# Spectral image filter followed by a top-two mixture-of-experts feed-forward layer

A Trainium2 kernel in raw Bass, and a series of changes to it. Each change is traced through the code, then its result is given.

The kernel filters the images through matmuls with Hartley tables and per-bin gains, normalises the result, and routes each token to two of 16 experts. Tokens are handled as `HALVES` = 2 halves of `HT` = 32 tiles. For each tile the vector engine builds one-hot matrices in a ring of `HOTS` = 4, the tensor engine sorts the tokens with them, and the scalar engine copies the sorted rows out for GpSimd to scatter to DRAM. The expert loop runs `up`, `gate`, `product`, `down` and `y_out` over groups of four blocks, after which `gather`, `weigh`, `high_part`, `low_part`, `back_to_tokens` and `add_tiles` gather, weight and sum the outputs per token. Every engine has its own program, and explicit semaphore counts order all shared SBUF and PSUM buffers.

## The inputs

The reference program's inputs, by name, type and shape:

~~~text
x: float32 [8, 64, 32, 32]
L0_conv_w_in: float32 [16, 64]
L0_conv_w_out: float32 [64, 16]
L0_conv_bin_weights: float32 [16, 8, 3]
L0_ffn_gate_w: float32 [64, 16]
L0_ffn_gate_b: float32 [16]
L0_ffn_w1: float32 [16, 64, 128]
L0_ffn_w2: float32 [16, 64, 128]
L0_ffn_w3: float32 [16, 128, 64]
~~~

## The kernel

This version passes the check below. Parts that the changes do not touch are left out, as marked.

~~~python
from contextlib import ExitStack
import numpy as np
import concourse.bass as bass
from concourse import mybir
F32 = mybir.dt.float32
F16 = mybir.dt.float16
BF16 = mybir.dt.bfloat16
I32 = mybir.dt.int32
U16 = mybir.dt.uint16
ALU = mybir.AluOpType
ACT = mybir.ActivationFunctionType
AX_X = mybir.AxisListType.X
B, C, H, W = 8, 64, 32, 32
M = 16
N_ANGLES, RADIUS_WIDTH, OVERLAP = 8, 8, 1.5
N_RADII = max(H // 2, W // 2) // RADIUS_WIDTH + 1
AR = N_ANGLES * N_RADII
E, HID = 16, 128
P = 128
G = B // 2
PIX = H * W
COLS = G * PIX
BLK = 512
NBLK = COLS // BLK
QUADS, KT, QPIX = 4, 2, PIX // 4
TILES = COLS * 2 // P
HT = TILES // 2
BT = TILES // NBLK
PTILES = TILES // 2
TOKW = P + 2 * M + 2
HALVES = 2
GRP = 4
TGROUPS = (2 * P + E * (GRP - 1)) // GRP
TSLOTS = TGROUPS * GRP
GBLK = P // GRP
QUAD = 4
SLOT_BLOCKS = -(-((HT * TGROUPS + E * (GBLK - 1)) // GBLK) // QUAD) * QUAD
NQ = SLOT_BLOCKS // QUAD
OCT = 8
OCTETS = -(-SLOT_BLOCKS // OCT)
X_GROUPS = SLOT_BLOCKS * GBLK + HT * TGROUPS
OROWS = OCT * P
EPS_CONV_LN, EPS_FFN_LN, EPS_MAG = 1e-6, 1e-5, 1e-8
SQRT_MIN = 2.0 ** -116
WSCALE = 64.0
HSCALE = 8.0
FAR = 1e30
MEANS_AT = 4
ROUND = 2.0 ** 23
EC = P // HT
CHUNKS = E // EC
BELOW_AT = 0
IOTA_AT = BELOW_AT + P
LOCAL_AT = IOTA_AT + TSLOTS
WIDTH = (E + EC * (CHUNKS - 1) + 1) * HT
GLOBAL_AT = LOCAL_AT + WIDTH
SIZE_AT = GLOBAL_AT + WIDTH
STEP_AT = SIZE_AT + E + EC * (CHUNKS - 1)
END_AT = STEP_AT + E + 1
SPARE_AT = END_AT + E
PERM = SPARE_AT + HT
HOTS = 4
SORT_RING = 8
SORT_PAIR = (6, 7)
HOTT_BANK, WLOC_BANK, Y_BANK, XT_BANK = 3, 5, 4, 6
OWNERS_AFTER, ROUTE_AFTER, PLACES_AFTER = 4, 14, 26
UPFRONT, SORT_STEPS = 8, 12
XG_RING, YS_RING, YL_RING = 4, 8, 8
SPLIT_RING = 4
ACC_BANKS, HOTT_TAIL, OUT_BANKS = (5, 7), (0, 1), (2, 3)
RET_START, RET_STEPS, BACK_LAG = 3, 16, 3
ADD_LAG = 6
TURN = 4
OUT_AT = {2: 0, 5: 1, 8: 2, 11: 3, 15: 4, 23: 5, 31: 6}
SLOT_GROUPS = SLOT_BLOCKS * GBLK
EXPERT = 4 * HID + 2 * C
FETCH_AHEAD = 2
WT_SCALE = 1024.0
DOWN_LAG = 2
RING = 4
def hartley_tables():
    xy = np.arange(QPIX)
    x, y = xy // 16, xy % 16
    out = []
    for sign in (1.0, -1.0):
        t = np.empty((QPIX, 4, QPIX))
# ... lines 87 to 93 left out
    tile = lambda t: np.ascontiguousarray(t.reshape(KT, P, 4, QPIX).transpose(1, 0, 2, 3).reshape(P, -1).astype(np.float32))
    return tile(fwd), tile(neg), tile(inv)
def bin_table():
    f = np.float32
# ... lines 98 to 115 left out
def constant_tile():
    eye = np.eye(P)
    mean = np.kron(np.eye(2), np.full((C, C), 1.0 / C))
    rev = np.broadcast_to((E - np.arange(E))[None, :, None], (P, E, HT)).reshape(P, -1)
    lane = np.arange(P)[:, None]
    return np.ascontiguousarray(np.concatenate([eye, eye - mean, mean, rev, lane, GRP * lane], 1).astype(np.float32))
# ... lines 122 to 136 left out
def build(nc, x, w_in, w_out, bin_w, gate_w, gate_b, w1, w2, w3, t_const, t_perm, t_fwd, t_neg, t_inv, t_bins, out):
    ctx = ExitStack()
    with ctx:
        def sb(name, shape, dt=F32):
            return ctx.enter_context(nc.sbuf_tensor(name, shape, dt))
        def sem(name):
            return ctx.enter_context(nc.semaphore(name))
# ... lines 144 to 176 left out
        gate_b_all = sb("gate_b_all", [P, E])
        w_raw = sb("w_raw", [P, E * (2 * HID + C)])
        w1_raw = w_raw[:, 0:E * HID].rearrange("p (e n) -> p e n", e=E)
        w2_raw = w_raw[:, E * HID:2 * E * HID].rearrange("p (e n) -> p e n", e=E)
        w3_raw = w_raw[:, 2 * E * HID:E * (2 * HID + C)].rearrange("p (e n) -> p e n", e=E)
        w_raw16 = w_raw[:, :].bitcast(F16)
        xg = w_raw16[:, 0:XG_RING * OROWS].rearrange("p (o n) -> p o n", n=OROWS)
        w_all = sb("w_all", [P, E, EXPERT], U16)
        w1_hi, w1_lo, w2_hi, w2_lo = (w_all[:, :, a * HID:(a + 1) * HID].bitcast(F16) for a in range(4))
        w3_all = w_all[:, :, 4 * HID:].bitcast(F32)
        xs = sb("xs", [P, COLS])
        scratch = sb("scratch", [P, 4, 2, BLK])
        xq = scratch[:, :, :, :].rearrange("p a b n -> p (a b n)")
        ct = sb("ct", [P, PTILES, TOKW])
        ssq1, std1, rstd1, rstd1_1 = (sb(n, [P, TILES]) for n in ("ssq1", "std1", "rstd1", "rstd1_1"))
        half_b = sb("half_b", [P, BLK])
        fold1 = sb("fold1", [P, 2, 2, QPIX])
        power = sb("power", [P, 2, 2, BLK])
        work = sb("work", [P, 5, 2 * BLK])
        pw, pwc, mag, gain = (work[:, a, :].rearrange("p (k n) -> p k n", k=2) for a in range(4))
        fold2 = work[:, 4, :].rearrange("p (c n) -> p c n", c=4)
        fetched_w = work[:, :, :].rearrange("p a n -> p (a n)").bitcast(U16).rearrange("p (r n) -> p r n", n=EXPERT)
        proj = pw[:, :, :].rearrange("p a (u r) -> p (a u) r", r=2 * M)
        rmag, passed, guard, small = (scratch[:, k, :, :] for k in range(4))
        filt = sb("filt", [P, 4, QPIX])
        enh = sb("enh", [P, 4, QPIX])
        cen_sq = sb("cen_sq", [P, 2, BLK])
        ssq = sb("ssq", [P, TILES])
        mean1 = sb("mean1", [P, TILES])
        std_t, rstd_t = sb("std_t", [P, TILES]), sb("rstd_t", [P, TILES])
        tok = sb("tok", [P, 2, BT, C])
        lg, lg2 = (t[:, :, :].rearrange("p k (e t) -> p k e t", e=E) for t in (mag, gain))
        cand = sb("cand", [P, 2, E, HT], BF16)
        chosen = sb("chosen", [P, HALVES, 2, E, HT], F16)
        m1, m2 = sb("m1", [P, 2, HT]), sb("m2", [P, 2, HT])
        top = sb("top", [P, 2, HT], BF16)
        gap, ratio, total = (sb(n, [P, 2, HT]) for n in ("gap", "ratio", "total"))
        wt = sb("wt", [P, 2, 2, HT])
        wt_parts = sb("wt_parts", [P, HALVES, 2, HT, 2], F16)
        w_loc = sb("w_loc", [TGROUPS, HALVES, HT, GRP])
        groups_f, groups = sb("groups_f", [P, HALVES, CHUNKS]), sb("groups", [P, HALVES, CHUNKS], F16)
        nblk_f, nblk = sb("nblk_f", [E, HALVES]), sb("nblk", [E, HALVES], F16)
        block_end = sb("block_end", [E, HALVES])
        past = sb("past", [E, HALVES, SLOT_BLOCKS], F16)
# ... lines 221 to 240 left out
        sorted_x = [nc.dram_tensor(f"sorted_x{k}", (X_GROUPS * GRP, 2 * C), F16).ap() for k in range(HALVES)]
        sorted_y = [nc.dram_tensor(f"sorted_y{k}", (SLOT_BLOCKS * P, C), F32).ap() for k in range(HALVES)]
        banks = [ctx.enter_context(nc.psum_tensor(f"banks{i}", [P, 2, BLK], F32)) for i in range(4)]
# ... lines 244 to 250 left out
        id16_set, bw_set = sem("id16_set"), sem("bw_set")
        wraw_done, whi_done, wsplit = sem("wraw_done"), sem("whi_done"), sem("wsplit")
        gate_set = sem("gate_set")
        in_tables, rev_set, in_centre, centre_set, wide_set, w_ps, w_set = (sem(n) for n in ("in_tables", "rev_set", "in_centre", "centre_set", "wide_set", "w_ps", "w_set"))
# ... lines 255 to 263 left out
            sem(n) for n in ("cen_ps", "cen_done", "censq_done", "ssq_done", "stdt_done", "rstdt_done"))
        tok_done, hi_done, lo_done, xp_ps, xp_done = (sem(n) for n in ("tok_done", "hi_done", "lo_done", "xp_ps", "xp_done"))
        lg_done, lg_out, gap_done, ratio_done, wt_done = (sem(n) for n in ("lg_done", "lg_out", "gap_done", "ratio_done", "wt_done"))
        in_perm = sem("in_perm")
        chosen_done, counts_ps, groups_done, sizes_ps, nblk_done, local_ps, local_done, addr_ps, addr_done = (
            sem(n) for n in ("chosen_done", "counts_ps", "groups_done", "sizes_ps", "nblk_done", "local_ps", "local_done", "addr_ps",
                             "addr_done"))
        past_done, owner_ps, owner_done = (sem(n) for n in ("past_done", "owner_ps", "owner_done"))
        hot_done, sort_ps, sorted_done = (sem(n) for n in ("hot_done", "sort_ps", "sorted_done"))
        wloc_ps, wloc_done, hott_ps, hott_done = (sem(n) for n in ("wloc_ps", "wloc_done", "hott_ps", "hott_done"))
        scattered = [sem(f"scattered{r}") for r in range(SORT_RING)]
        in_xg = [sem(f"in_xg{o}") for o in range(XG_RING)]
        xt_ps, xt_done, h1_done, h2_done, silu_done, hid_done, y_ps, y_done, fetched = (
            sem(n) for n in ("xt_ps", "xt_done", "h1_done", "h2_done", "silu_done", "hid_done", "y_ps", "y_done", "fetched"))
        y_stored = [sem(f"y_stored{r}") for r in range(YS_RING)]
        gathered = [sem(f"gathered{r}") for r in range(YL_RING)]
        yw_done, yhi_done, ylo_done, back_ps, added = (sem(n) for n in ("yw_done", "yhi_done", "ylo_done", "back_ps", "added"))
        out_ps, res_done = sem("out_ps"), sem("res_done")
        stored = [sem(f"stored{r}") for r in range(2)]
        x_v = x.rearrange("(g h) c a b -> (h c) g (a b)", h=2)
        out_v = out.rearrange("(g h) c a b -> (h c) g (a b)", h=2)
        x_img = xs[:, :].rearrange("p (n k x q y) -> p n k q x y", n=NBLK, k=KT, q=2, y=16)
        ct_cen = ct[:, :, 0:P].rearrange("p u (h c) -> p u h c", h=2)
        weight_parts = ((w1_raw, w1_hi, w1_lo), (w2_raw, w2_hi, w2_lo))
        def mean_cols(t):
            return t.rearrange("p (h c) -> p h c", h=2)[:, :, 0]
        def per_tile(t, width):
            return t.rearrange("p (u h) -> p u h", h=2).unsqueeze(3).to_broadcast([P, t.shape[-1] // 2, 2, width])
        def blocks_of(o):
            return min(OCT, SLOT_BLOCKS - OCT * o)
        def quads_through(n):
            return NQ * (n // OCTETS) + min(2 * (n % OCTETS) + 2, NQ)
        def tiles_in(i, first, steps):
            return range(HT * (i - first) // steps, HT * (i - first + 1) // steps) if first <= i < first + steps else ()
        def sorts_in(i):
            left = HT - UPFRONT
            return range(HT + UPFRONT + left * i // SORT_STEPS, HT + UPFRONT + left * (i + 1) // SORT_STEPS) if i < SORT_STEPS else ()
        block = ctx.enter_context(nc.Block())
        @block.sync
        def _(sp):
# ... lines 304 to 321 left out
            def store(n):
                sp.wait_ge(res_done, n + 1)
                sp.dma_start(out_v[:, n // 2, (n % 2) * BLK:(n % 2 + 1) * BLK], res[:, n % 2, :]).then_inc(stored[n % 2], 16)
            sp.wait_ge(zeros_set, 1)
            for k in range(HALVES):
                sp.dma_start(sorted_x[k][0:SLOT_BLOCKS * P, :].rearrange("(p a b) c -> p a (b c)", p=P, b=QUAD),
                             zeros[:, :].unsqueeze(1).to_broadcast([P, NQ, QUAD * P])).then_inc(padded, 16)
            sp.wait_ge(wsplit, 3)
            def load(n):
                k, o = n // OCTETS, n % OCTETS
                w = blocks_of(o) * P
                if o == 0:
                    for r in range(SORT_RING):
                        sp.wait_ge(scattered[r], 16 * (k + 1) * HT // SORT_RING)
                if n >= XG_RING:
                    sp.wait_ge(xt_ps, n - XG_RING + 1)
                sp.dma_start(xg[:, n % XG_RING, 0:w].rearrange("p (h n) -> p h n", n=GRP * P),
                             sorted_x[k][o * OROWS:o * OROWS + w, :].rearrange("(h p s) c -> p h (s c)", p=P, s=GRP)).then_inc(in_xg[n % XG_RING], 16)
            def store_y(q):
                k, i = q // NQ, q % NQ
                rows = sorted_y[k][i * BLK:(i + 1) * BLK, :].rearrange("(b g s) c -> s g b c", b=QUAD, s=GRP)
                sp.wait_ge(y_done, q + 1)
                for s in range(GRP):
                    sp.dma_start(rows[s], ys[q % YS_RING][s * GBLK:(s + 1) * GBLK, :].rearrange("g (b c) -> g b c", b=QUAD)).then_inc(y_stored[q % YS_RING], 16)
            for n in range(XG_RING):
                load(n)
# ... lines 348 to 358 left out
        def _(act):
            loaded = []
            def load_table(func):
                loaded.append(func)
                nc.scalar.activation(warm[:, len(loaded) - 1:len(loaded)], eps_conv[:, :], func)
# ... lines 364 to 368 left out
            def squares(n):
                if n >= 2:
                    act.wait_ge(ssq1_done, n - 1)
                for k in range(2):
                    act.wait_ge(ct_ps, 2 * n + k + 1)
                    nc.scalar.activation(cen_sq[:, n % 2, k * 2 * P:(k + 1) * 2 * P].rearrange("p (u n) -> p u n", u=2),
                                         bank[(2 * n + k) % 6][:, 0:2 * TOKW].rearrange("p (u n) -> p u n", u=2)[:, :, 0:P],
                                         ACT.Square).then_inc(sq_done, 1)
# ... lines 377 to 396 left out
            def high_weights(n):
                raw, hi, _ = weight_parts[n]
                act.wait_ge((in_w1, in_w2)[n], 32)
                nc.scalar.activation(raw, raw, ACT.Copy, scale=WSCALE).then_inc(wraw_done, 1)
                act.wait_ge(wraw_done, n + 1)
                nc.scalar.copy(hi, raw).then_inc(whi_done, 1)
# ... lines 403 to 405 left out
            def powers(k):
                act.wait_ge(dft_done, k + 1)
                nc.scalar.activation(power[:, k, 0, :], bank[k][:, :], ACT.Square)
                nc.scalar.activation(power[:, k, 1, :], bank[2 + k][:, :], ACT.Square).then_inc(pow_a, 1)
            def log_power(k):
                act.wait_ge(pow_sum, k + 1)
                nc.scalar.activation(mag[:, k, :], pwc[:, k, :], ACT.Ln, scale=0.5).then_inc(ln_done, 1)
            def inverse_magnitude(k):
                act.wait_ge(ln_done, k + 1)
                nc.scalar.activation(rmag[:, k, :], mag[:, k, :], ACT.Exp, scale=-0.5).then_inc(mag_done, 1)
# ... lines 416 to 424 left out
            for k in range(2):
                act.wait_ge(filt_tp, k + 1)
                nc.scalar.copy(filt_t[:, 2 * k:2 * k + 2, :, :], bank[4 + k][:, :].rearrange("p (c k n) -> p c k n", c=2, k=KT)).then_inc(filt_to, 1)
                if k == 0:
                    act.wait_ge(in_w3, 16)
                    nc.scalar.activation(w3_all, w3_raw, ACT.Copy, scale=WSCALE).then_inc(wsplit, 1)
            load_table(ACT.Sqrt)
            act.wait_ge(inv_done, 1)
            nc.scalar.copy(half_b[:, :], bank[0][:, :]).then_inc(even_out, 1)
            def high(n):
                act.wait_ge(tok_done, n + 1)
                nc.scalar.copy(parts[:, BT * n:BT * (n + 1), 0, :], tok[:, n % 2, :, :]).then_inc(hi_done, 1)
            def transposed_out(n):
                act.wait_ge(xp_ps, n + 1)
                if n >= 2:
                    act.wait_ge(lg_done, n - 1)
                nc.scalar.copy(xp[:, n % 2, :], bank[4 + n % 2].bitcast(F16)).then_inc(xp_done, 1)
            for n in range(NBLK + 3):
                if n < NBLK:
# ... lines 444 to 456 left out
            def gap_exponential(k):
                act.wait_ge(gap_done, k + 1)
                nc.scalar.activation(ratio[:, k, :], gap[:, k, :], ACT.Exp).then_inc(ratio_done, 1)
            def sorted_out(n):
                act.wait_ge(sort_ps, n + 1)
                if n >= SORT_RING:
                    act.wait_ge(scattered[n % SORT_RING], 16 * (n // SORT_RING))
                nc.scalar.copy(sorted_t[n % SORT_RING], bank[SORT_PAIR[n % 2] if n < HT else SORT_PAIR[1]][0:TGROUPS, :]).then_inc(sorted_done, 1)
            def hott_out(n):
                act.wait_ge(hott_ps, n + 1)
                if n >= HT:
                    act.wait_ge(back_ps, n - HT + 1)
                nc.scalar.copy(hott[n % HT].rearrange("g s t -> g (s t)"),
                               bank[HOTT_TAIL[n % 2] if n >= HT else HOTT_BANK][0:TGROUPS, :]).then_inc(hott_done, 1)
            load_table(ACT.Exp)
            gap_exponential(0)
            act.wait_ge(wsplit, 3)
            for t in range(HT):
                sorted_out(t)
# ... lines 476 to 481 left out
            def tokens_out(n):
                w = blocks_of(n % OCTETS) * P
                act.wait_ge(xt_ps, n + 1)
                if n >= 2:
                    act.wait_ge(h2_done, quads_through(n - 2))
                nc.scalar.copy(xt[:, n % 2, 0:w], bank[XT_BANK].bitcast(F16)[:, 0:w]).then_inc(xt_done, 1)
            def gate(q):
                act.wait_ge(h1_done, q + 1)
                if q >= 2:
                    act.wait_ge(hid_done, q - 1)
                nc.scalar.activation(gated[:, q % 2, :], bank[q % 2], ACT.Silu, scale=1.0 / WSCALE).then_inc(silu_done, 1)
            def y_out(q):
                act.wait_ge(y_ps, q + 1)
                if q >= YS_RING:
                    act.wait_ge(y_stored[q % YS_RING], 16 * GRP * (q // YS_RING))
                nc.scalar.activation(ys[q % YS_RING], bank[Y_BANK][:, 0:QUAD * C], ACT.Copy, scale=1.0 / (WSCALE * HSCALE * WT_SCALE)).then_inc(y_done, 1)
            def high_part(m):
                act.wait_ge(yw_done, m + 1)
                if m >= SPLIT_RING:
                    act.wait_ge(back_ps, m - SPLIT_RING + 1)
                nc.scalar.copy(y_parts[m % SPLIT_RING][:, :, 0, :], yw[m % 2]).then_inc(yhi_done, 1)
            def result(n):
                act.wait_ge(out_ps, n + 1)
                if n >= 2:
                    act.wait_ge(stored[n % 2], 16 * (n // 2))
                nc.scalar.copy(res[:, n % 2, :].rearrange("p (k x q y) -> p k q x y", k=KT, q=2, y=16),
                               bank[OUT_BANKS[n % 2]].rearrange("p (k q x y) -> p k q x y", k=KT, q=2, y=16)).then_inc(res_done, 1)
# ... lines 509 to 533 left out
        def _(pe):
            def keep_warm(count, spare):
                for _ in range(count):
                    nc.tensor.matmul(spare, centre, xs[:, 0:BLK], start=True, stop=True)
            pe.wait_ge(in_centre, 16)
            pe.wait_ge(in_win, 16 * 2)
            nc.tensor.matmul(bank[7][:, 0:2 * M], centre, w_in_bd[:, :], start=True, stop=True).then_inc(w_ps, 1)
            pe.wait_ge(centre_set, 1)
            pe.wait_ge(w_set, 1)
# ... lines 543 to 551 left out
            pe.wait_ge(w_set, 1)
            nc.tensor.matmul(bank[7][:, 0:2 * P], w_out_all[:, :], cst[:, P:3 * P], start=True, stop=True).then_inc(w_ps, 1)
            pe.wait_ge(bw_set, 1)
            pe.wait_ge(in_bins, 16)
# ... lines 556 to 634 left out
            def window(base, c, first, count):
                at = base + (first - EC * c + EC * (CHUNKS - 1)) * HT
                return perm[:, at:at + count * HT]
            def places_for(k):
                pe.wait_ge(chosen_done, k + 1)
                if k:
                    pe.wait_ge(owner_done, k)
                misc = bank[4]
                for c in range(CHUNKS):
# ... lines 644 to 661 left out
                sized = nblk[:, k:k + 1].to_broadcast([E, P])
                nc.tensor.matmul(misc[:, P:P + HT], counted[0], window(GLOBAL_AT, 0, 0, 1), start=True, stop=True)
                nc.tensor.matmul(misc[0:E, 5:6], ends_of, nblk[:, k:k + 1], start=True, stop=True)
                for c in range(CHUNKS):
                    nc.tensor.matmul(bank[2], counted[c], window(GLOBAL_AT, c, 1, E), start=(c == 0), stop=False)
                nc.tensor.matmul(bank[2][:, (E - 1) * HT:E * HT], ones[0:E, :], spare_of, start=False, stop=False)
                nc.tensor.matmul(bank[2], sized, steps_of[:, 1:].unsqueeze(2).to_broadcast([E, E, HT]), start=False, stop=True).then_inc(addr_ps, 1)
            def owners_for(k):
                pe.wait_ge(past_done, k + 1)
                nc.tensor.matmul(bank[4][0:HT, 2 * P:2 * P + SLOT_BLOCKS], ones[0:E, 0:HT], past[:, k, :], start=True, stop=True).then_inc(owner_ps, 1)
            def sort_tile(n):
                k, t = n // HT, n % HT
                pe.wait_ge(hot_done, n + 1)
                if n >= HT:
                    pe.wait_ge(sorted_done, n)
                elif n >= 2:
                    pe.wait_ge(sorted_done, n - 1)
                if n == 1:
                    pe.wait_ge(lg_out, 2)
                dst = bank[SORT_PAIR[n % 2] if n < HT else SORT_PAIR[1]][0:TGROUPS, :]
                for s in range(GRP):
                    for j in range(2):
                        last = nc.tensor.matmul(dst[:, s * P:(s + 1) * P], hots[n % HOTS][:, j, :, s],
                                                parts[:, n, :, :].rearrange("p a c -> p (a c)"), start=(j == 0), stop=(j == 1))
                last.then_inc(sort_ps, 1)
                if t == 0:
                    pe.wait_ge(wt_done, k + 1)
                    if k:
                        pe.wait_ge(wloc_done, k)
                for s in range(GRP):
                    at = 2 * (GRP * t + s)
                    for j in range(2):
                        last = nc.tensor.matmul(bank[WLOC_BANK][0:TGROUPS, at:at + 2], hots[n % HOTS][:, j, :, s], wt_parts[:, k, j, t, :],
                                                start=(j == 0), stop=(j == 1))
                last.then_inc(wloc_ps, 1)
            def turn_hots(n, use):
                pe.wait_ge(hot_done, use + 1)
                if n < HT:
                    if n >= 1:
                        pe.wait_ge(hott_done, n)
                elif n >= HT + 2:
                    pe.wait_ge(hott_done, n - 1)
                dst = bank[HOTT_TAIL[n % 2] if n >= HT else HOTT_BANK][0:TGROUPS, :]
                for s in range(GRP):
                    for j in range(2):
                        last = nc.tensor.matmul(dst[:, s * P:(s + 1) * P], hots[use % HOTS][:, j, :, s], ident16[:, :], start=(j == 0), stop=(j == 1))
                last.then_inc(hott_ps, 1)
            pe.wait_ge(id16_set, 2)
            pe.wait_ge(in_perm, 16)
# ... lines 711 to 720 left out
                sort_tile(HT + n)
            def transpose_tokens(n):
                k, o = n // OCTETS, n % OCTETS
                pe.wait_ge(in_xg[n % XG_RING], 16 * (n // XG_RING + 1))
                if n >= 1:
                    pe.wait_ge(xt_done, n)
                for b in range(blocks_of(o)):
                    last = nc.tensor.transpose(bank[XT_BANK].bitcast(F16)[:, b * P:(b + 1) * P], xg[:, n % XG_RING, b * P:(b + 1) * P], ident16[:, :])
                last.then_inc(xt_ps, 1)
            def weights_of(q, b, a, width):
                return fetched_w[:, (q % RING) * QUAD + b, a * HID:a * HID + width]
            def up(k, i):
                q, n = NQ * k + i, OCTETS * k + i // 2
                if i % 2 == 0:
                    pe.wait_ge(xt_done, n + 1)
                tokens = xt[:, n % 2, (i % 2) * BLK:(i % 2 + 1) * BLK].rearrange("p (s b g) -> p b s g", s=GRP, b=QUAD)
                pe.wait_ge(fetched, q + 1)
                for a, first_bank, out_done, in_use in ((0, 0, h1_done, silu_done), (2, 2, h2_done, hid_done)):
                    if q >= 2:
                        pe.wait_ge(in_use, q - 1)
                    for b in range(QUAD):
                        dst = bank[first_bank + q % 2][:, b * P:(b + 1) * P]
                        nc.tensor.matmul(dst, weights_of(q, b, a, HID).bitcast(F16), tokens[:, b, :, :], start=True, stop=False)
                        last = nc.tensor.matmul(dst, weights_of(q, b, a + 1, HID).bitcast(F16), tokens[:, b, :, :], start=False, stop=True)
                    last.then_inc(out_done, 1)
            def down(q):
                pe.wait_ge(hid_done, q + 1)
                if q >= 1:
                    pe.wait_ge(y_done, q)
                for b in range(QUAD):
                    last = nc.tensor.matmul(bank[Y_BANK][:, b * C:(b + 1) * C], hid[:, q % RING, b * P:(b + 1) * P],
                                            weights_of(q, b, 4, 2 * C).bitcast(F32), start=True, stop=True)
                last.then_inc(y_ps, 1)
            def back_to_tokens(m):
                g = m // TURN
                pe.wait_ge(ylo_done, m + 1)
                pe.wait_ge(hott_done, m + 1)
                if m % TURN == 0 and g >= 2:
                    pe.wait_ge(added, g - 1)
                dst = bank[ACC_BANKS[g % 2]][:, (m % TURN) * P:(m % TURN + 1) * P]
                for s in range(GRP):
                    last = nc.tensor.matmul(dst, hott[m % HT][:, s, :], y_parts[m % SPLIT_RING][:, s, :, :].rearrange("g a c -> g (a c)"),
                                            start=(s == 0), stop=(s == GRP - 1))
                last.then_inc(back_ps, 1)
            def transpose_sums(n):
                pe.wait_ge(added, 2 * (n + 1))
                if n >= 2:
                    pe.wait_ge(res_done, n - 1)
                for u in range(4):
                    last = nc.tensor.transpose(bank[OUT_BANKS[n % 2]][:, u * P:(u + 1) * P], ct[:, 4 * n + u, 0:P], ident)
                last.then_inc(out_ps, 1)
            pe.wait_ge(owner_done, HALVES)
            pe.wait_ge(sorted_done, HT)
            for k in range(HALVES):
                if k:
                    pe.wait_ge(sorted_done, HALVES * HT)
                    pe.wait_ge(wloc_done, HALVES)
                transpose_tokens(OCTETS * k)
                for i in range(NQ + DOWN_LAG):
                    if i % 2 == 0 and i // 2 + 1 < OCTETS:
                        transpose_tokens(OCTETS * k + i // 2 + 1)
                    if i < NQ:
                        up(k, i)
                    if i >= DOWN_LAG:
                        down(NQ * k + i - DOWN_LAG)
                    if k == 0:
                        for n in sorts_in(i):
                            sort_tile(n)
                    else:
                        for m in tiles_in(i, RET_START, RET_STEPS):
                            if m >= BACK_LAG:
                                back_to_tokens(m - BACK_LAG)
            for m in range(HT - BACK_LAG, HT):
                back_to_tokens(m)
            pe.wait_ge(silu_done, HALVES * NQ)
            pe.wait_ge(hid_done, HALVES * NQ)
            for n in range(TURN):
                turn_hots(HT + n, HALVES * HT + n)
# ... lines 799 to 809 left out
        def _(dve):
            own = [0]
            def step(ins):
                own[0] += 1
                ins.then_inc(dve_own, 1)
                dve.wait_ge(dve_own, own[0])
# ... lines 816 to 844 left out
            def over_columns(out_tile):
                pairs = out_tile.rearrange("p (a b) n -> p a b n", a=2)
                nc.vector.tensor_tensor(pairs[:, :, 0, :], fold1[:, :, 0, :], fold1[:, :, 1, :], ALU.add)
                return nc.vector.tensor_tensor(pairs[:, :, 1, :], fold1[:, :, 0, :], fold1[:, :, 1, :], ALU.subtract)
# ... lines 849 to 855 left out
            def power_sum(k):
                dve.wait_ge(pow_a, k + 1)
                step(nc.vector.tensor_tensor(pw[:, k, :], power[:, k, 0, :], power[:, k, 1, :], ALU.add))
                nc.vector.tensor_scalar(pwc[:, k, :], pw[:, k, :], 2 * SQRT_MIN, None, ALU.max).then_inc(pow_sum, 1)
            def pass_through(k):
                dve.wait_ge(gain_out, k + 1)
                nc.vector.tensor_tensor(passed[:, k, :], bank[k][:, :], gain[:, k, :], ALU.mult)
                step(nc.vector.scalar_tensor_tensor(guard[:, k, :], pw[:, k, :], 0.0, gain[:, k, :], ALU.is_equal, ALU.mult))
                step(nc.vector.scalar_tensor_tensor(guard[:, k, :], guard[:, k, :], EPS_MAG, passed[:, k, :], ALU.mult, ALU.add))
            def add_small(k):
                dve.wait_ge(mag_done, k + 1)
                step(nc.vector.scalar_tensor_tensor(small[:, k, :], passed[:, k, :], EPS_MAG, rmag[:, k, :], ALU.mult, ALU.mult))
                nc.vector.tensor_tensor(filt[:, 2 * k:2 * k + 2, :].rearrange("p c n -> p (c n)"), guard[:, k, :], small[:, k, :],
                                        ALU.add).then_inc(filt_done, 1)
# ... lines 870 to 908 left out
            def logits_out(k):
                dve.wait_ge(lg_done, (k + 1) * NBLK // 2)
                nc.vector.scalar_tensor_tensor(lg[:, k, :, :], bank[6 + k][:, :].rearrange("p (t e) -> p e t", e=E), 1.0 / WSCALE,
                                               gate_b_all[:, :].unsqueeze(2).to_broadcast([P, E, HT]), ALU.mult, ALU.add).then_inc(lg_out, 1)
            def route(k):
                def over_experts(t):
                    return t[:, k, :].unsqueeze(1).to_broadcast([P, E, HT])
                def largest_of(t, largest):
                    return nc.vector.tensor_reduce(largest[:, k, :], t[:, k, :, :].rearrange("p e t -> p t e"), AX_X, ALU.max)
                def first_of(onehot, logit, largest):
                    step(nc.vector.tensor_tensor(cand[:, k, :, :], logit[:, k, :, :], over_experts(largest), ALU.is_equal))
                    step(nc.vector.tensor_tensor(cand[:, k, :, :], cand[:, k, :, :], rev_iota[:, :, :], ALU.mult))
                    step(largest_of(cand, top))
                    return nc.vector.tensor_tensor(onehot, cand[:, k, :, :], over_experts(top), ALU.is_equal)
                if k == 0:
                    logits_out(0)
                dve.wait_ge(lg_out, k + 1)
                step(largest_of(lg, m1))
                step(first_of(chosen[:, k, 0, :, :], lg, m1))
# ... lines 928 to 931 left out
            def weights(k):
                dve.wait_ge(ratio_done, k + 1)
                step(nc.vector.tensor_scalar(total[:, k, :], ratio[:, k, :], 1.0, 1.0 / WT_SCALE, ALU.add, ALU.mult))
                step(nc.vector.reciprocal(wt[:, k, 0, :], total[:, k, :]))
                step(nc.vector.tensor_tensor(wt[:, k, 1, :], wt[:, k, 0, :], ratio[:, k, :], ALU.mult))
                step(nc.vector.tensor_copy(wt_parts[:, k, :, :, 0], wt[:, k, :, :]))
                nc.vector.tensor_tensor(wt_parts[:, k, :, :, 1], wt[:, k, :, :], wt_parts[:, k, :, :, 0], ALU.subtract).then_inc(wt_done, 1)
            def rounded_up(out, in_f, count, offset, scale, unit):
                step(nc.vector.tensor_scalar(in_f, count, offset, scale, ALU.add, ALU.mult))
                return nc.vector.tensor_scalar(out, in_f, ROUND * unit, ROUND * unit, ALU.add, ALU.subtract)
            def of_choice(out, table, k):
                step(nc.vector.tensor_tensor(picked, table.rearrange("p (e t) -> p e t", e=E).unsqueeze(1).to_broadcast([P, 2, E, HT]),
                                             chosen[:, k, :, :, :], ALU.mult))
                return nc.vector.tensor_reduce(out, picked.rearrange("p j e t -> p j t e"), AX_X, ALU.add)
# ... lines 946 to 960 left out
            def one_hots(use):
                n = use - HT if use >= HALVES * HT else use
                k, t = n // HT, n % HT
                before = use - HOTS
                if before >= HALVES * HT:
                    dve.wait_ge(hott_ps, before - HT + 1)
                elif before >= HT:
                    dve.wait_ge(wloc_ps, before + 1)
                elif before >= 0:
                    dve.wait_ge(hott_ps, before + 1)
                for j in range(2):
                    last = nc.vector.tensor_scalar(hots[use % HOTS][:, j, :, :].rearrange("p g s -> p (g s)"), slot_iota, local[:, k, j, t:t + 1],
                                                   None, ALU.is_equal)
                last.then_inc(hot_done, 1)
            def slot_weights(k):
                dve.wait_ge(wloc_ps, HT * (k + 1))
                pairs = bank[WLOC_BANK][0:TGROUPS, 0:2 * GRP * HT].rearrange("g (t s a) -> g t s a", s=GRP, a=2)
                nc.vector.tensor_reduce(w_loc[:, k, :, :], pairs, AX_X, ALU.add).then_inc(wloc_done, 1)
            def owners_of(k):
                step(nc.vector.tensor_copy(block_end[:, k:k + 1], bank[4][0:E, 5:6]))
                nc.vector.tensor_scalar(past[:, k, :], slot_iota[0:E, 0:SLOT_BLOCKS], block_end[:, k:k + 1], None, ALU.is_ge).then_inc(past_done, 1)
                dve.wait_ge(owner_ps, k + 1)
                nc.vector.tensor_scalar(owner[:, k, 0:SLOT_BLOCKS], bank[4][0:1, 2 * P:2 * P + SLOT_BLOCKS], float(E - 1), None, ALU.min).then_inc(owner_done, 1)
            def add_mean(n):
                dve.wait_ge(mean1_done, 1)
                nc.vector.tensor_tensor(ct_cen[:, 4 * n:4 * n + 4, :, :], ct_cen[:, 4 * n:4 * n + 4, :, :],
                                        per_tile(mean1[:, BT * n:BT * (n + 1)], C), ALU.add).then_inc(x1t_done, 1)
# ... lines 988 to 999 left out
                    sort_places(1)
                    owners_of(1)
                one_hots(t)
            weights(1)
            for n in range(NBLK):
                add_mean(n)
            slot_weights(0)
            for n in range(UPFRONT):
                one_hots(HT + n)
            regs = [[nc.vector.alloc_register(f"owner{s}_{b}") for b in range(OCT)] for s in range(2)]
            experts = {}
            def fetch(q):
                k, i = q // NQ, q % NQ
                n, o = OCTETS * k + i // 2, i // 2
                if i % 2 == 0:
                    used = regs[n % 2][0:blocks_of(o)]
                    nc.vector.load(used, owner[0:1, k, o * OCT:o * OCT + len(used)])
                    experts[n] = [nc.vector.snap(r, min_val=0, max_val=E - 1) for r in used]
                if q >= RING:
                    dve.wait_ge(y_ps, q - RING + 1)
                for b in range(QUAD):
                    last = nc.vector.tensor_copy(fetched_w[:, (q % RING) * QUAD + b, :],
                                                 w_all[:, bass.ds(experts[n][(i % 2) * QUAD + b], 1), :].rearrange("p o n -> p (o n)"))
                last.then_inc(fetched, 1)
            def product(q):
                dve.wait_ge(silu_done, q + 1)
                dve.wait_ge(h2_done, q + 1)
                if q >= RING:
                    dve.wait_ge(y_ps, q - RING + 1)
                nc.vector.scalar_tensor_tensor(hid[:, q % RING, :], bank[2 + q % 2], HSCALE / WSCALE, gated[:, q % 2, :], ALU.mult, ALU.mult).then_inc(hid_done, 1)
            def weigh(m):
                k, t = m // HT, m % HT
                dve.wait_ge(gathered[m % YL_RING], 16 * (m // YL_RING + 1))
                if m >= 2:
                    dve.wait_ge(ylo_done, m - 1)
                nc.vector.tensor_tensor(yw[m % 2], yl[m % YL_RING].rearrange("g (s c) -> g s c", s=GRP),
                                        w_loc[:, k, t, :].unsqueeze(2).to_broadcast([TGROUPS, GRP, C]), ALU.mult).then_inc(yw_done, 1)
            def low_part(m):
                dve.wait_ge(yw_done, m + 1)
                dve.wait_ge(yhi_done, m + 1)
                nc.vector.tensor_tensor(y_parts[m % SPLIT_RING][:, :, 1, :], yw[m % 2], y_parts[m % SPLIT_RING][:, :, 0, :], ALU.subtract).then_inc(ylo_done, 1)
            def add_tiles(g):
                dve.wait_ge(back_ps, TURN * (g + 1))
                x1 = ct_cen[:, 2 * g:2 * g + 2, :, :]
                parts_of = bank[ACC_BANKS[g % 2]].rearrange("p (u h a c) -> p u h a c", u=2, h=2, a=2)
                step(nc.vector.tensor_tensor(x1, x1, parts_of[:, :, :, 0, :], ALU.add))
                nc.vector.tensor_tensor(x1, x1, parts_of[:, :, :, 1, :], ALU.add).then_inc(added, 1)
            def return_step(m):
                k, t = m // HT, m % HT
                weigh(m)
                if t >= 1:
                    low_part(m - 1)
                if t >= ADD_LAG and (t - ADD_LAG) % TURN == 0:
                    add_tiles(m // TURN - ADD_LAG // TURN)
            def return_end(k):
                low_part(HT * (k + 1) - 1)
                add_tiles((HT * (k + 1)) // TURN - 1)
            dve.wait_ge(wsplit, 3)
            dve.wait_ge(owner_done, HALVES)
            dve.wait_ge(x1t_done, NBLK)
            for q in range(FETCH_AHEAD):
                fetch(q)
            for k in range(HALVES):
                for i in range(NQ):
                    q = NQ * k + i
                    product(q)
                    if q + FETCH_AHEAD < HALVES * NQ:
                        fetch(q + FETCH_AHEAD)
                    if k == 0:
                        for n in sorts_in(i):
                            one_hots(n)
                        if i == SORT_STEPS + 1:
                            slot_weights(1)
                    else:
                        if i == 0:
                            dve.wait_ge(wloc_done, HALVES)
                        for m in tiles_in(i, RET_START, RET_STEPS):
                            return_step(m)
# ... lines 1078 to 1086 left out
        def _(pool):
# ... lines 1088 to 1103 left out
            for n, (raw, hi, lo) in enumerate(weight_parts):
                pool.wait_ge(whi_done, n + 1)
                nc.gpsimd.tensor_tensor(lo, raw, hi, ALU.subtract).then_inc(wsplit, 1)
            for n in range(NBLK):
                pool.wait_ge(hi_done, n + 1)
                nc.gpsimd.tensor_tensor(parts[:, BT * n:BT * (n + 1), 1, :], tok[:, n % 2, :, :], parts[:, BT * n:BT * (n + 1), 0, :],
                                        ALU.subtract).then_inc(lo_done, 1)
            def scatter(n):
                k, t = n // HT, n % HT
                nc.gpsimd.indirect_dma_start(
                    out=sorted_x[k].rearrange("(g s) c -> g (s c)", s=GRP), out_offset=bass.IndirectOffsetOnAxis(ap=addr[:, k, t:t + 1], axis=0),
                    in_=sorted_t[n % SORT_RING], in_offset=None).then_inc(scattered[n % SORT_RING], 16)
            def gather(m):
                k, t = m // HT, m % HT
                nc.gpsimd.indirect_dma_start(
                    out=yl[m % YL_RING], out_offset=None, in_=sorted_y[k].rearrange("(g s) c -> g (s c)", s=GRP),
                    in_offset=bass.IndirectOffsetOnAxis(ap=back[:, k, t:t + 1], axis=0)).then_inc(gathered[m % YL_RING], 16)
            pool.wait_ge(padded, 16 * HALVES)
            for n in range(HALVES * HT):
# ... lines 1123 to 1126 left out
            for m in range(HALVES * HT):
                if m % HT == 0:
                    for r in range(YS_RING):
                        pool.wait_ge(y_stored[r], 16 * GRP * len(range(r, NQ * (m // HT + 1), YS_RING)))
                if m >= YL_RING:
                    pool.wait_ge(yw_done, m - YL_RING + 1)
                gather(m)
_INS = ["x", "L0_conv_w_in", "L0_conv_w_out", "L0_conv_bin_weights", "L0_ffn_gate_w", "L0_ffn_gate_b",
        "L0_ffn_w1", "L0_ffn_w2", "L0_ffn_w3"]
def kernel(**inputs):
# ... lines 1137 to 1147 left out
    for name, a in list(laid_out.items()) + list(tables.items()):
        a = np.ascontiguousarray(a)
        arrays[f"in_{name}"] = a
        args.append(nc.dram_tensor(f"in_{name}", a.shape, mybir.dt.from_np(a.dtype), kind="ExternalInput").ap())
    args.append(nc.dram_tensor("out", (B, C, H, W), F32, kind="ExternalOutput").ap())
# ... lines 1153 to 1156 left out
~~~

## The check

Each version is built for the chip and then run in the instruction-level simulator with its race detector on. The run must end, and the outputs must be finite and agree with the reference within bounds. A version can fail by a data race (a PSUM bank conflict among them), a semaphore race, a deadlock, NaN or inf, wrong values, a read of memory that it has not written, or a refusal by the build. The simulator fills memory that was never written with NaN and refuses most reads of bytes that still belong to an earlier tile.

## Change 1, to the kernel above

~~~diff
--- before.py
+++ after.py
@@ -693,7 +693,8 @@
                     for j in range(2):
                         last = nc.tensor.matmul(bank[WLOC_BANK][0:TGROUPS, at:at + 2], hots[n % HOTS][:, j, :, s], wt_parts[:, k, j, t, :],
                                                 start=(j == 0), stop=(j == 1))
-                last.then_inc(wloc_ps, 1)
+                if t == HT - 1:
+                    last.then_inc(wloc_ps, 1)
             def turn_hots(n, use):
                 pe.wait_ge(hot_done, use + 1)
                 if n < HT:
~~~

The change makes `sort_tile` increment `wloc_ps` only for the last tile of each half instead of for every tile. Two things are to be checked: whether the wait for `HT * (k + 1)` on `wloc_ps` in `slot_weights` is met by the increments issued, and whether the wait for `before + 1` in `one_hots` is reachable and follows the last reads of that `hots` slot.

`slot_weights(k)` opens with `dve.wait_ge(wloc_ps, HT * (k + 1))`. `TILES` is 4096 * 2 / 128 = 64, so `HT` is 32 and k = 0 asks for 32. The increment in `sort_tile` now stands under `if t == HT - 1:`, true only for n = 31 and n = 63. After the whole first half `wloc_ps` holds 1, and 2 is its ceiling.

The circle closes there. The vector engine's program has `slot_weights(0)` ahead of `one_hots(HT + n)`, so `hot_done` stays at 32. `sort_tile(32)` on the tensor engine waits for 33 on `hot_done`, so n = 63 is never sorted. Behind it `sorted_out(32)` waits for `sort_ps` at 33, and `store_y(0)` waits for a `y_done` that no `down` has led to.

In `one_hots`, use = 36 gives `before` = 32, and `dve.wait_ge(wloc_ps, before + 1)` asks for 33 against that ceiling of 2. This is a second unreachable wait, and the matmuls of `sort_tile(32)` that read the slot last carry no increment. It stands later in the vector program, so the engine parks at `slot_weights(0)` first.

Verdict: it deadlocks.

Result: the version deadlocked.

~~~text
DeadlockException: Deadlock detected!
simulate(): machine quiescent with 17 timeline(s) still parked — deadlock:
  core 0 I-2835: parked on SemWait { wait: SyncWait { sync_type: semaphore, id: 194, ant_name: Some("hot_done"), wait_mode: sem_ge_imm, wait_value: Some(33), wait_reg: None }, receive_overhead_ns: 12 }
  core 0 I-6008: parked on SemWait { wait: SyncWait { sync_type: semaphore, id: 197, ant_name: Some("wloc_ps"), wait_mode: sem_ge_imm, wait_value: Some(32), wait_reg: None }, receive_overhead_ns: 7 }
  core 0 I-6010: parked on DeviceAcquire { device: Engine { engine: DVE, component: WAIT_STAGE }, role: OTHER, parts: DeviceParts { mask: 65535, mode: 0 } }
  core 0 I-6011: parked on DeviceAcquire { device: Engine { engine: DVE, component: WAIT_STAGE }, role: OTHER, parts: DeviceParts { mask: 65535, mode: 0 } }
[cut]
~~~

## Change 2, to the kernel above

This one passes the check and is taken as given; a later change starts from it.

~~~diff
--- before.py
+++ after.py
@@ -74,7 +74,6 @@
 OUT_AT = {2: 0, 5: 1, 8: 2, 11: 3, 15: 4, 23: 5, 31: 6}
 SLOT_GROUPS = SLOT_BLOCKS * GBLK
 EXPERT = 4 * HID + 2 * C
-FETCH_AHEAD = 2
 WT_SCALE = 1024.0
 DOWN_LAG = 2
 RING = 4
@@ -727,29 +726,34 @@
                 for b in range(blocks_of(o)):
                     last = nc.tensor.transpose(bank[XT_BANK].bitcast(F16)[:, b * P:(b + 1) * P], xg[:, n % XG_RING, b * P:(b + 1) * P], ident16[:, :])
                 last.then_inc(xt_ps, 1)
-            def weights_of(q, b, a, width):
-                return fetched_w[:, (q % RING) * QUAD + b, a * HID:a * HID + width]
-            def up(k, i):
+            regs = [[nc.tensor.alloc_register(f"owner{s}_{b}") for b in range(OCT)] for s in range(3)]
+            def owners(n):
+                k, o = n // OCTETS, n % OCTETS
+                used = regs[n % 3][0:blocks_of(o)]
+                nc.tensor.load(used, owner[0:1, k, o * OCT:o * OCT + len(used)])
+                return [nc.tensor.snap(r, min_val=0, max_val=E - 1) for r in used]
+            def of_expert(e, a, width):
+                return w_all[:, bass.ds(e, 1), a * HID:a * HID + width].rearrange("p o n -> p (o n)")
+            def up(k, i, experts):
                 q, n = NQ * k + i, OCTETS * k + i // 2
                 if i % 2 == 0:
                     pe.wait_ge(xt_done, n + 1)
                 tokens = xt[:, n % 2, (i % 2) * BLK:(i % 2 + 1) * BLK].rearrange("p (s b g) -> p b s g", s=GRP, b=QUAD)
-                pe.wait_ge(fetched, q + 1)
                 for a, first_bank, out_done, in_use in ((0, 0, h1_done, silu_done), (2, 2, h2_done, hid_done)):
                     if q >= 2:
                         pe.wait_ge(in_use, q - 1)
                     for b in range(QUAD):
                         dst = bank[first_bank + q % 2][:, b * P:(b + 1) * P]
-                        nc.tensor.matmul(dst, weights_of(q, b, a, HID).bitcast(F16), tokens[:, b, :, :], start=True, stop=False)
-                        last = nc.tensor.matmul(dst, weights_of(q, b, a + 1, HID).bitcast(F16), tokens[:, b, :, :], start=False, stop=True)
+                        nc.tensor.matmul(dst, of_expert(experts[(i % 2) * QUAD + b], a, HID).bitcast(F16), tokens[:, b, :, :], start=True, stop=False)
+                        last = nc.tensor.matmul(dst, of_expert(experts[(i % 2) * QUAD + b], a + 1, HID).bitcast(F16), tokens[:, b, :, :], start=False, stop=True)
                     last.then_inc(out_done, 1)
-            def down(q):
+            def down(q, experts):
                 pe.wait_ge(hid_done, q + 1)
                 if q >= 1:
                     pe.wait_ge(y_done, q)
                 for b in range(QUAD):
                     last = nc.tensor.matmul(bank[Y_BANK][:, b * C:(b + 1) * C], hid[:, q % RING, b * P:(b + 1) * P],
-                                            weights_of(q, b, 4, 2 * C).bitcast(F32), start=True, stop=True)
+                                            of_expert(experts[(q % NQ % 2) * QUAD + b], 4, 2 * C).bitcast(F32), start=True, stop=True)
                 last.then_inc(y_ps, 1)
             def back_to_tokens(m):
                 g = m // TURN
@@ -770,19 +774,22 @@
                     last = nc.tensor.transpose(bank[OUT_BANKS[n % 2]][:, u * P:(u + 1) * P], ct[:, 4 * n + u, 0:P], ident)
                 last.then_inc(out_ps, 1)
             pe.wait_ge(owner_done, HALVES)
+            pe.wait_ge(wsplit, 3)
             pe.wait_ge(sorted_done, HT)
             for k in range(HALVES):
                 if k:
                     pe.wait_ge(sorted_done, HALVES * HT)
                     pe.wait_ge(wloc_done, HALVES)
+                experts = {0: owners(OCTETS * k)}
                 transpose_tokens(OCTETS * k)
                 for i in range(NQ + DOWN_LAG):
                     if i % 2 == 0 and i // 2 + 1 < OCTETS:
+                        experts[i // 2 + 1] = owners(OCTETS * k + i // 2 + 1)
                         transpose_tokens(OCTETS * k + i // 2 + 1)
                     if i < NQ:
-                        up(k, i)
+                        up(k, i, experts[i // 2])
                     if i >= DOWN_LAG:
-                        down(NQ * k + i - DOWN_LAG)
+                        down(NQ * k + i - DOWN_LAG, experts[(i - DOWN_LAG) // 2])
                     if k == 0:
                         for n in sorts_in(i):
                             sort_tile(n)
@@ -1006,21 +1013,6 @@
             slot_weights(0)
             for n in range(UPFRONT):
                 one_hots(HT + n)
-            regs = [[nc.vector.alloc_register(f"owner{s}_{b}") for b in range(OCT)] for s in range(2)]
-            experts = {}
-            def fetch(q):
-                k, i = q // NQ, q % NQ
-                n, o = OCTETS * k + i // 2, i // 2
-                if i % 2 == 0:
-                    used = regs[n % 2][0:blocks_of(o)]
-                    nc.vector.load(used, owner[0:1, k, o * OCT:o * OCT + len(used)])
-                    experts[n] = [nc.vector.snap(r, min_val=0, max_val=E - 1) for r in used]
-                if q >= RING:
-                    dve.wait_ge(y_ps, q - RING + 1)
-                for b in range(QUAD):
-                    last = nc.vector.tensor_copy(fetched_w[:, (q % RING) * QUAD + b, :],
-                                                 w_all[:, bass.ds(experts[n][(i % 2) * QUAD + b], 1), :].rearrange("p o n -> p (o n)"))
-                last.then_inc(fetched, 1)
             def product(q):
                 dve.wait_ge(silu_done, q + 1)
                 dve.wait_ge(h2_done, q + 1)
@@ -1054,17 +1046,11 @@
             def return_end(k):
                 low_part(HT * (k + 1) - 1)
                 add_tiles((HT * (k + 1)) // TURN - 1)
-            dve.wait_ge(wsplit, 3)
-            dve.wait_ge(owner_done, HALVES)
             dve.wait_ge(x1t_done, NBLK)
-            for q in range(FETCH_AHEAD):
-                fetch(q)
             for k in range(HALVES):
                 for i in range(NQ):
                     q = NQ * k + i
                     product(q)
-                    if q + FETCH_AHEAD < HALVES * NQ:
-                        fetch(q + FETCH_AHEAD)
                     if k == 0:
                         for n in sorts_in(i):
                             one_hots(n)
~~~

## Change 3, on top of change 2

This one passes the check and is taken as given; a later change starts from it.

~~~diff
--- before.py
+++ after.py
@@ -194,7 +194,6 @@
         work = sb("work", [P, 5, 2 * BLK])
         pw, pwc, mag, gain = (work[:, a, :].rearrange("p (k n) -> p k n", k=2) for a in range(4))
         fold2 = work[:, 4, :].rearrange("p (c n) -> p c n", c=4)
-        fetched_w = work[:, :, :].rearrange("p a n -> p (a n)").bitcast(U16).rearrange("p (r n) -> p r n", n=EXPERT)
         proj = pw[:, :, :].rearrange("p a (u r) -> p (a u) r", r=2 * M)
         rmag, passed, guard, small = (scratch[:, k, :, :] for k in range(4))
         filt = sb("filt", [P, 4, QPIX])
@@ -272,8 +271,8 @@
         wloc_ps, wloc_done, hott_ps, hott_done = (sem(n) for n in ("wloc_ps", "wloc_done", "hott_ps", "hott_done"))
         scattered = [sem(f"scattered{r}") for r in range(SORT_RING)]
         in_xg = [sem(f"in_xg{o}") for o in range(XG_RING)]
-        xt_ps, xt_done, h1_done, h2_done, silu_done, hid_done, y_ps, y_done, fetched = (
-            sem(n) for n in ("xt_ps", "xt_done", "h1_done", "h2_done", "silu_done", "hid_done", "y_ps", "y_done", "fetched"))
+        xt_ps, xt_done, h1_done, h2_done, silu_done, hid_done, y_ps, y_done = (
+            sem(n) for n in ("xt_ps", "xt_done", "h1_done", "h2_done", "silu_done", "hid_done", "y_ps", "y_done"))
         y_stored = [sem(f"y_stored{r}") for r in range(YS_RING)]
         gathered = [sem(f"gathered{r}") for r in range(YL_RING)]
         yw_done, yhi_done, ylo_done, back_ps, added = (sem(n) for n in ("yw_done", "yhi_done", "ylo_done", "back_ps", "added"))
~~~

## Change 4, to the kernel above

~~~diff
--- before.py
+++ after.py
@@ -1031,7 +1031,7 @@
                 k, t = m // HT, m % HT
                 dve.wait_ge(gathered[m % YL_RING], 16 * (m // YL_RING + 1))
                 if m >= 2:
-                    dve.wait_ge(ylo_done, m - 1)
+                    dve.wait_ge(yhi_done, m - 1)
                 nc.vector.tensor_tensor(yw[m % 2], yl[m % YL_RING].rearrange("g (s c) -> g s c", s=GRP),
                                         w_loc[:, k, t, :].unsqueeze(2).to_broadcast([TGROUPS, GRP, C]), ALU.mult).then_inc(yw_done, 1)
             def low_part(m):
~~~

The change makes `weigh(m)` wait for `m - 1` on `yhi_done` instead of on `ylo_done` before it writes `yw[m % 2]`. Two things are to be checked: whether the read of `yw[m % 2]` in `low_part(m - 2)` is ordered before that write, and whether `yhi_done` at `m - 1` means that `high_part(m - 2)` has finished reading the same buffer.

`low_part(m - 2)` reads `yw[m % 2]`, since m - 2 and m have the same parity, and its completion raises `ylo_done`. Take m = 2. `tiles_in` gives two tiles a step, so i = 3 issues `weigh(0)`, `weigh(1)`, `low_part(0)`, and i = 4 issues `product`, `fetch`, then `weigh(2)`. `weigh(2)` now waits for 1 on `yhi_done`, the value `low_part(0)` itself waited for before reading `yw[0]`. The waits in that `product` and `fetch` rest on products and fetches issued ahead of `low_part(0)`, and `gathered[2]` counts a DMA.

So nothing tells `weigh(2)` that the read of `yw[0]` has ended. The Trainium skill's VectorE page says the drain between operations is not a data fence. This hazard is a write after a read on a strict FIFO, while that page reports stale data for reads after writes; the race detector still demands a wait.

For the other reader, `high_part` attaches one `yhi_done` increment per tile to its copy. A count of m - 1 covers tiles 0 to m - 2, so the scalar engine's read is ordered. The race is with `low_part` alone.

Verdict: it fails with a data race.

Result: the version failed with a data race.

~~~text
RaceCondition: Single-core race (core 0)
WRITE(cand) without proper synchronization with prior op READ(cand) which is DVE instruction #448, but this WRITE is only synchronized with DVE instructions through #447.
Prior Instruction I-7305 : DVE TensorTensor wait:S[yhi_done]>=1 out=[dt.float16@chosen_set+64:[[2048, 76], [128, 4], [1, 64]]] in=[dt.float32@cand_set:[[512, 76], [1, 256]], dt.float16@chosen_set:[[2048, 76], [128, 4], [1, 64]]] op=AluOpType.subtract  update:S[ylo_done]++1
Current Instruction I-7358 : DVE TensorTensor wait:S[yhi_done]>=1 out=[dt.float32@cand_set:[[512, 76], [1, 256]]] in=[dt.float32@xs_set+2560:[[4096, 76], [1, 256]], dt.float32@w_loc_set+8:[[256, 76], [1, 4], [0, 64]]] op=AluOpType.mult  update:S[yw_done]++1
~~~

## Change 5, on top of change 3

~~~diff
--- before.py
+++ after.py
@@ -773,7 +773,6 @@
                     last = nc.tensor.transpose(bank[OUT_BANKS[n % 2]][:, u * P:(u + 1) * P], ct[:, 4 * n + u, 0:P], ident)
                 last.then_inc(out_ps, 1)
             pe.wait_ge(owner_done, HALVES)
-            pe.wait_ge(wsplit, 3)
             pe.wait_ge(sorted_done, HT)
             for k in range(HALVES):
                 if k:
~~~

The change removes the tensor engine's wait for 3 on `wsplit` ahead of the loop that calls `up` and `down`. Two things are to be checked: whether the tensor engine's remaining waits order the GpSimd writes of `w1_lo` and `w2_lo` before `up` reads them, and whether they order the scalar engine's writes of `w1_hi`, `w2_hi` and `w3_all` before `up` and `down` read those.

The low parts are written by GpSimd: `nc.gpsimd.tensor_tensor(lo, raw, hi, ALU.subtract).then_inc(wsplit, 1)` runs for n = 0 and 1, giving 2 of the 3 counts of `wsplit`. The scalar engine executes `act.wait_ge(wsplit, 3)` before `for t in range(HT):` calls `sorted_out(t)`, so each of those 32 copies, which raise `sorted_done`, starts after `wsplit` is 3. The tensor engine still has `pe.wait_ge(sorted_done, HT)`, with `HT` = 32, ahead of the loop. Passing it therefore implies that both low parts are complete, and `up` reads `w1_lo` and `w2_lo` behind that line.

The third count of `wsplit` is attached to the scalar activation that writes `w3_all`, so the same chain puts that write ahead of `down`. The high parts come from `nc.scalar.copy(hi, raw).then_inc(whi_done, 1)`, and GpSimd waits for `whi_done` at n + 1 before each subtraction. The two GpSimd counts thus follow both high writes.

The Trainium skill's PSUM page states that an increment attached to an engine instruction fires on its completion. Every increment in this chain is of that kind, so all five weight parts precede the reads.

Verdict: it passes the check.

Result: the version passed the check.
